# A change to a kernel

A Trainium2 kernel in raw Bass. Each change is traced through the code before it is run; then its result is given, and at the end why.

## The inputs

From the reference program:

~~~python
kernel_name = 'mk_sandwich_d2_jaxref_r8_0da542'
~~~

The reference program's inputs, by name, type and shape:

~~~text
L0_attn_x: float32 [8, 512, 128]
L0_attn_Wq: float32 [128, 1024]
L0_attn_Wk: float32 [128, 256]
L0_attn_Wv: float32 [128, 256]
L0_attn_Wo: float32 [1024, 128]
L0_ffn_shared_w1: float32 [512, 128]
L0_ffn_shared_b1: float32 [512]
L0_ffn_shared_w2: float32 [128, 512]
L0_ffn_shared_b2: float32 [128]
L0_ffn_router_w: float32 [8, 128]
L0_ffn_router_b: float32 [8]
L0_ffn_spec_w1: float32 [8, 512, 128]
L0_ffn_spec_b1: float32 [8, 512]
L0_ffn_spec_w2: float32 [8, 128, 512]
L0_ffn_spec_b2: float32 [8, 128]
L1_attn_w_Q: float32 [128, 128]
L1_attn_w_K: float32 [128, 128]
L1_attn_w_V: float32 [128, 128]
L1_ffn_rW1: float32 [128, 256]
L1_ffn_rb1: float32 [256]
L1_ffn_rW2: float32 [256, 4]
L1_ffn_rb2: float32 [4]
L1_ffn_We1: float32 [4, 128, 512]
L1_ffn_be1: float32 [4, 512]
L1_ffn_We2: float32 [4, 512, 128]
L1_ffn_be2: float32 [4, 128]
~~~

## The kernel

This version passes the check below. Parts that the changes do not touch are left out, as marked.

~~~python
import math
from contextlib import ExitStack
import concourse.bass as bass
from concourse import mybir
from concourse.alu_op_type import AluOpType as ALU
ACT = mybir.ActivationFunctionType
F32 = mybir.dt.float32
F32R = mybir.dt.float32r
BF16 = mybir.dt.bfloat16
AX_X = mybir.AxisListType.X
P = 128
NSEQ, T, C = 8, 512, 128
NB = T // P
H0, KV0, D0 = 16, 4, 64
HALF = D0 // 2
NG = H0 // 4
H1, D1 = 16, 8
E0, E1 = 8, 4
FF = 512
NF = FF // P
EPS = 1e-5
BIG = 1e30
UNITS = H0 * NB
# ... lines 24 to 31 left out
RING = 3
PAIRBANK = [0, 6, 4, 0, 0]
YBANK, YLAST = 7, 6
SBANK = 3
QKBANK, VBANK = 0, 2
GROUPS = 4
# ... lines 38 to 60 stand in the diff
        order.append(body[used])
        used += 1
    while ("bias", 0, 0) not in body[:used]:
        order.append(body[used])
        used += 1
    rest, at = body[used:], 0
    for v in range(PAIRS):
        order.append(("max", v, 0))
# ... lines 69 to 75 stand in the diff
        top = [base]
        def size(shape, dt):
# ... lines 78 to 81 left out
        def sb(name, shape, dt=F32):
            t = nc.alloc_sbuf_tensor_at(name, shape, dt, offset=top[0])
            top[0] += size(shape, dt)
            return t
# ... lines 86 to 89 left out
        def sub(reg, name, shape, dt=F32):
            t = nc.alloc_sbuf_tensor_at(name, shape, dt, offset=reg[0])
            reg[0] += size(shape, dt)
            assert reg[0] <= reg[1], name
            return t
        def sem(name):
            return ctx.enter_context(nc.semaphore(name))
        ps = ctx.enter_context(nc.psum_tensor("ps", [P, 8, 512], F32))
# ... lines 98 to 102 left out
        ident, identb, maskb = sb("ident", [P, P]), sb("identb", [P, P], BF16), sb("maskb", [P, P], BF16)
        f0w1, f0b1 = sb("f0w1", [P, E0 + 1, FF]), sb("f0b1", [P, E0 + 1, NF])
        f0w2, f0b2 = sb("f0w2", [P, E0 + 1, NF, C]), sb("f0b2", [E0 + 1, C])
        r0w, r0b = sb("r0w", [P, E0]), sb("r0b", [P, E0])
        w1q, w1k, w1v = sb("w1q", [P, P]), sb("w1k", [P, P]), sb("w1v", [P, P])
        f1w1, f1b1 = sb("f1w1", [P, E1, FF]), sb("f1b1", [P, E1, NF])
        f1w2, f1b2 = sb("f1w2", [P, E1, NF, C]), sb("f1b2", [E1, C])
        r1w1, r1b1 = sb("r1w1", [P, 2 * P]), sb("r1b1", [P, 2])
        r1w2, r1b2 = sb("r1w2", [P, 2, E1]), sb("r1b2", [P, E1])
        ranks = sb("ranks", [P, E0])
        neghalf = sb("neghalf", [P, NB])
        euler = sb("euler", [P, NB * E0])
        x0, x1, x2, x3 = (sb(f"x{i}", [P, NB, C]) for i in range(4))
# ... lines 116 to 127 stand in the diff
        qst, kst = sub(r_k, "qst", [P, HQ, T], F32R), sub(r_k, "kst", [P, HQ, T], F32R)
        r_h = region(16)
        hi = nc.alloc_sbuf_tensor_at("hi", [P, 2, 2, T], F32R, offset=r_h[0])
        lo = nc.alloc_sbuf_tensor_at("lo", [P, 2, 2, T], F32R, offset=r_h[0] + 8192)
        r_t = region(16)
        hid0 = nc.alloc_sbuf_tensor_at("hid0", [P, NF, T], F32, offset=r_t[0] + 8192)
        yt = nc.alloc_sbuf_tensor_at("yt", [P, H0 // 2, T], F32, offset=r_t[0])
        tmp = nc.alloc_sbuf_tensor_at("tmp", [P, NB, C], F32, offset=r_t[0])
        t12 = sub(r_t, "t12", [P, 2, T])
        t34 = sub(r_t, "t34", [P, 2, T])
        r_p = region(25)
        hid = [hid0,
               nc.alloc_sbuf_tensor_at("hid1", [P, NF, T], F32, offset=r_p[0] + 16384)]
# ... lines 141 to 147 left out
        combt = nc.alloc_sbuf_tensor_at("combt", [E0 + 1, T], F32, offset=top[0])
        mrow = nc.alloc_sbuf_tensor_at("mrow", [P, T], F32R, offset=top[0])
        top[0] += 4 * T
        sel, turn = sb("sel", [P, 4, P], F32R), sb("turn", [P, HQ, P], F32R)
        nmw = sb("nmw", [P, NB, GROUPS, 32], F32R)
        nm = sb("nm", [P, 8])
        sums, rsum = sb("sums", [P, 2, NB]), sb("rsum", [P, 2, NB])
        r_s = [top[0], top[0] + 800]
        rt = {k: nc.alloc_sbuf_tensor_at("rt_" + k, [P, NB, E0 + 1], F32, offset=r_s[0] + 160 * n)
              for n, k in enumerate(("lg", "eq", "oh1", "msk", "ex"))}
        nm1 = sub(r_s, "nm1", [P, NB, GROUPS, HQ])
        rc1 = sub(r_s, "rc1", [P, NB * H1])
        top[0] += 800
        rt["comb"] = sb("comb", [P, NB, E0 + 1])
        rm = sb("rm", [P, 4, NB])
        assert top[0] <= nc.sbuf_usable_end, (top[0], nc.sbuf_usable_end)
        rotated = nc.dram_tensor("rotated", [1 + NG, 2, P, 2, T], F32).ap()
        s_w = sem("s_w"); s_comb1 = sem("s_comb1"); s_const = sem("s_const"); s_wscaled = sem("s_wscaled")
        s_wf = sem("s_wf"); s_ident = sem("s_ident")
        a_in = sem("a_in")
        stats = {k: sem("stats_" + k) for k in ("ai", "ao", "bi", "bo", "ci", "co", "di", "do")}
        rs_ready = {k: sem("rs_" + k) for k in ("ai", "ao", "bi", "bo", "ci", "co", "di", "do")}
        xn_ready = {k: sem("xn_" + k) for k in "abcd"}
        xt_ps = {k: sem("xtps_" + k) for k in "abcd"}
        xt_ready = {k: sem("xt_" + k) for k in "abcd"}
        res_done = {k: sem("res_" + k) for k in "abcd"}
        chain = {k: sem("chain_" + k) for k in "abcdz"}
        pch = {k: sem("pch_" + k) for k in ("ai", "ao", "bi", "bo", "ci", "co", "di", "do", "rope")}
        a_pair_ps = sem("a_pair_ps"); a_pair_act = sem("a_pair_act"); a_t12 = sem("a_t12")
        a_oa = sem("a_oa"); a_ob = sem("a_ob"); a_hi = sem("a_hi"); a_lo = sem("a_lo")
        a_v_ps = sem("a_v_ps"); a_v = sem("a_v")
        a_scr = sem("a_scr")
        a_kst = sem("a_kst"); a_qst = [sem(f"a_qst{g}") for g in range(NG)]
        a_s = sem("a_s"); a_nm = sem("a_nm"); a_exp = sem("a_exp")
        a_rs = sem("a_rs"); a_pn = sem("a_pn"); a_tr = sem("a_tr"); a_pt = sem("a_pt")
        a_y_ps = sem("a_y_ps"); a_yt = sem("a_yt")
        a_pt_first = sem("a_pt_first")
        a_o_ps = sem("a_o_ps")
        c_qk_ps = sem("c_qk_ps"); c_v_ps = sem("c_v_ps"); c_v = sem("c_v")
        c_hi = sem("c_hi"); c_lo = sem("c_lo"); c_stack_ps = sem("c_stack_ps")
        c_qst = sem("c_qst"); c_kst = sem("c_kst"); s_sel = sem("s_sel")
        c_s1 = sem("c_s1"); c_nm = sem("c_nm")
        c_nmp = sem("c_nmp"); c_mt_ps = sem("c_mt_ps"); c_mrow = sem("c_mrow")
        c_s2 = sem("c_s2"); c_exp = sem("c_exp")
        c_pv = sem("c_pv"); c_z = sem("c_z")
        c_x3 = sem("c_x3"); c_zt = sem("c_zt"); c_att = sem("c_att")
# ... lines 194 to 202 stand in the diff
        FFN = {"b": dict(n=E0 + 1, routed=E0, w1=f0w1, b1=f0b1, w2=f0w2, b2=f0b2, rb=r0b),
               "d": dict(n=E1, routed=E1, w1=f1w1, b1=f1b1, w2=f1w2, b2=f1b2, rb=r1b2)}
        def xt_bank(k, b):
            if k == "a" or k == "c" and isinstance(b, int) and b == NSEQ - 1:
                return 5
# ... lines 208 to 213 stand in the diff
            return YLAST if e == n - 1 or parted and e == n - 2 else YBANK
        FIRST = (("wka", wka), ("wkb", wkb), ("wv0", wv0), ("cos", cos), ("sin", sin),
# ... lines 216 to 220 left out
        x_dram, out_dram = io["x"], io["out"]
        block = ctx.enter_context(nc.Block())
        @block.sync
        def _(sp):
            sp.dma_start(x0[:], x_dram[0]).then_inc(a_in, 16)
# ... lines 226 to 241 stand in the diff
                        if p == 0:
                            swapped = slice(HALF * ((r + 2) % 4), HALF * ((r + 2) % 4) + HALF)
                            sp.dma_start(ks1[rows, :, :].bitcast(F32), src).then_inc(a_kst, 16)
# ... lines 245 to 256 stand in the diff
            pool.memset(nmw[:].bitcast(F32), 0.0).then_inc(s_const, 1)
            pool.dma_start(r1b2[:], io["r1b2"]).then_inc(pool_dma, 16)
            pool.memset(vs[:, :, :, D1:D1 + 1], 1.0).then_inc(s_const, 1)
            pool.memset(euler[:], math.e).then_inc(s_const, 1)
            for e in range(E0):
                pool.memset(ranks[:, e:e + 1], float(E0 - e)).then_inc(s_const, 1)
            pool.memset(sel[:].bitcast(F32), 0.0).then_inc(s_const, 1)
            pool.wait_ge(s_const, 5 + E0)
            pool.wait_ge(s_ident, 16)
            one = x3[:, 0, 0:32]
            pool.tensor_tensor(one, ident[:, 0:32], ident[:, 32:64], ALU.add).then_inc(s_const, 1)
            pool.wait_ge(s_const, 6 + E0)
            pool.tensor_tensor(one, one, ident[:, 64:96], ALU.add).then_inc(s_const, 1)
            pool.wait_ge(s_const, 7 + E0)
            pool.tensor_tensor(one, one, ident[:, 96:128], ALU.add).then_inc(s_const, 1)
            pool.wait_ge(s_const, 8 + E0)
# ... lines 273 to 276 left out
            for hq in range(HQ):
                pool.tensor_tensor(turn[:, hq, :], one[:, 2 * hq:2 * hq + 1].broadcast_to([P, P]),
                                   one[:, 2 * hq + 1:2 * hq + 2].broadcast_to([P, P]), ALU.add).then_inc(s_sel, 1)
            def norm_scale(which, b):
                for h, half in enumerate(HALVES):
                    pool.wait_ge(stats[which], 2 * b + h + 1)
                    pool.nop(nofuse=True)
                    pool.tensor_scalar(rstd[:, half], mv[:, half, 1], EPS, None, ALU.add).then_inc(pch[which], 1)
# ... lines 285 to 287 left out
            def a_rope(b, start, end):
                for p in range(start, end):
                    pool.wait_ge(a_pair_act, 5 * b + p + 1)
                    if p > 0:
                        pool.wait_ge(a_ob, 5 * b + p)
                    pool.tensor_tensor(t34[:, 0, :], rab[:, p % 2, 0, :], sin[:], ALU.mult)
                    pool.tensor_tensor(t34[:, 1, :], rab[:, p % 2, 1, :], cos[:], ALU.mult).then_inc(pch["rope"], 1)
                    pool.wait_ge(pch["rope"], 5 * b + p + 1)
                    if p > 1:
                        pool.wait_ge(a_hi, 5 * b + p - 1)
                        pool.wait_ge(a_lo, 5 * b + p - 1)
                    pool.tensor_tensor(oab[:, p % 2, 1, :], t34[:, 0, :], t34[:, 1, :], ALU.add).then_inc(a_ob, 1)
            def c_residual(b):
                pool.wait_ge(pool_dma, 16 * b + 16)
                pool.wait_ge(res_done["b"], b + 1)
                pool.nop(nofuse=True)
                pool.tensor_copy(x3[:], x2[:]).then_inc(c_x3, 1)
            def out(b):
                pool.wait_ge(res_done["d"], b + 1)
                pool.dma_start(out_dram[b], x3[:]).then_inc(pool_dma, 16)
            def routing(k, b):
# ... lines 309 to 314 left out
                pool.tensor_tensor(rt["ex"][:, :, 0:r], euler[:, 0:NB * r].rearrange("p (t e) -> p t e", e=r),
                                   rt["lg"][:, :, 0:r], ALU.pow).then_inc(f_ex[k], 1)
# ... lines 317 to 365 left out
        def _(pe):
# ... lines 367 to 372 left out
            def a_pair(b, p, between=None):
                if p == 0:
                    pe.wait_ge(xt_ready["a"], b + 1)
# ... lines 376 to 391 left out
            def a_scores(b, h):
# ... lines 393 to 398 left out
                for i in range(NB):
                    u = NB * h + i
                    n = P * (i + 1)
                    if u >= 4:
                        pe.wait_ge(a_exp, UNITS * b + u - 3)
# ... lines 404 to 410 left out
            def a_main(b, k=None, n=None):
# ... lines 412 to 432 left out
                def project(pairs):
                    for t in range(NB):
                        for j in pairs:
                            last = pe.matmul(ps[:, t, 0:C], yt[:, j, t * P:t * P + P], wo[:, j, :],
# ... lines 437 to 439 left out
                for s in range(1, H0 + 3):
# ... lines 441 to 443 left out
                    if s >= 3 and s % 2:
                        pe.wait_ge(a_pt, H0 * b + 2 * j + 1)
# ... lines 446 to 458 stand in the diff
                        pe.wait_ge(a_exp, UNITS * b + UNITS)
                        project(range(2))
# ... lines 461 to 470 left out
            def c_project(b):
                pe.wait_ge(xt_ready["c"], b + 1)
# ... lines 473 to 480 left out
            def c_stacks(b, u):
# ... lines 482 to 493 left out
                pe.matmul(ps[:, u % 3, :], sel[rows, 2 * keys, :], chi[rows, keys, :], start=True, stop=False)
                pe.matmul(ps[:, u % 3, :], sel[rows, 2 * keys + 1, :], clo[rows, keys, :], start=False,
                          stop=True).then_inc(c_stack_ps, 1)
            def c_max_scores(k, b, c, v):
                i, hq, gp = v // 8, v // 2 % HQ, v % 2
                if v % 2 == 0 and v < 8:
                    pe.wait_ge(c_qst, HQ * c + hq + 1)
                    pe.wait_ge(c_kst, HQ * c + hq + 1)
# ... lines 502 to 509 stand in the diff
                    rows = slice(64 * gp + 32 * g, 64 * gp + 32 * g + 32)
                    last = pe.matmul(ps[:, 2 * gp + g, :], qst[rows, hq, i * P:i * P + P], kst[rows, hq, :],
                                     start=True, stop=True)
                last.then_inc(c_s1, 1)
            def c_turn(b):
                pe.wait_ge(c_nmp, b + 1)
                pe.nop(nofuse=True)
                for t in range(NB):
                    last = pe.transpose(ps[:, SBANK, t * P:t * P + P],
                                        nmw[:, t].bitcast(F32).rearrange("p g s -> p (g s)"), ident[:])
                last.then_inc(c_mt_ps, 1)
            def c_main(b, k, n, following):
                def scores(w):
                    hg, kb, gp = w // 8, (w // 2) % 4, w % 2
# ... lines 524 to 527 left out
                    for g in range(2):
                        rows = slice(64 * gp + 32 * g, 64 * gp + 32 * g + 32)
                        pe.matmul(ps[:, 2 * (w % 3) + g, :], kst[rows, hg, kb * P:kb * P + P], qst[rows, hg, :],
                                  start=True, stop=False)
                    for g in range(2):
                        rows = slice(64 * gp + 32 * g, 64 * gp + 32 * g + 32)
                        last = pe.matmul(ps[:, 2 * (w % 3) + g, :], turn[rows, hg, :], mrow[rows, :],
                                         start=False, stop=True)
                    last.then_inc(c_s2, 1)
# ... lines 537 to 544 stand in the diff
                        last = pe.matmul(ps[32 * g:32 * g + D1 + 1, 6 + hg % 2, :], vs[:, kb, 4 * hg + g, :],
                                         pt1[:, (2 * y + g // 2) % 4, g % 2, :],
                                         start=(kb == 0), stop=(kb == NB - 1), skip_group_check=True)
                    last.then_inc(c_pv, 1)
                for y in range(16 + 1):
                    if y < 16:
                        scores(2 * y)
                        scores(2 * y + 1)
# ... lines 553 to 558 stand in the diff
                pe.wait_ge(c_z, 4 * b + 4)
                for i in range(NB):
                    for hg in range(4):
                        last = pe.transpose(ps[:, 4 + i, hg * P:hg * P + P], zt[:, hg, i * P:i * P + P], ident[:])
                last.then_inc(c_zt, 1)
# ... lines 564 to 584 stand in the diff
                    for t in range(NB):
                        last = pe.transpose(ps[0:n, SBANK, t * P:t * P + P], rt["comb"][:, t, 0:n], ident[:])
# ... lines 587 to 596 stand in the diff
                    last = pe.matmul(ps[:, SBANK, t * E0:t * E0 + E0], xt_tile("b", b)[:, t * P:t * P + P], r0w[:],
                                     start=True, stop=True)
                last.then_inc(f_rps["b"], 1)
            def d_router(b):
                pe.wait_ge(xt_ready["d"], b + 1)
# ... lines 602 to 604 left out
            def d_logits(b, pieces):
                piece("d", b, *pieces[0])
                pe.wait_ge(d_rh, 2 * b + 2)
                for t in range(NB):
                    for f in range(2):
                        last = pe.matmul(ps[:, SBANK, t * E1:t * E1 + E1], rh[:, f, t * P:t * P + P],
                                         r1w2[:, f, :], start=(f == 0), stop=(f == 1))
                    if t == 1:
                        piece("d", b, *pieces[1])
                last.then_inc(f_rps["d"], 1)
            def phase_a(a, k, n):
# ... lines 616 to 623 left out
                pieces = beside_attention(k, FFN[k]["n"])[0]
                if k == "d":
                    d_router(n)
                    d_logits(n, pieces)
                else:
                    b_router(n)
                    for what, e, m in pieces[:2]:
                        piece(k, n, what, e, m)
                for what, e, m in pieces[2:NF]:
                    piece(k, n, what, e, m)
                a_pair(a, NG)
                for what, e, m in pieces[NF:-NB]:
                    piece(k, n, what, e, m)
                a_scores(a, 0)
                for what, e, m in pieces[-NB:]:
# ... lines 639 to 645 stand in the diff
                        c_max_scores(k, b, c, e)
                    elif what == "turn":
                        c_turn(c)
                    elif what != "split":
                        piece(k, b, what, e, m)
                c_main(c, k, b, following)
            def bridge(a, d):
                after = beside_attention("d", E1)[1] if d is not None else []
                for what, e, m in after[:NF - 1]:
                    piece("d", d, what, e, m)
                to_channels("c", a - 1)
                for what, e, m in after[NF - 1:]:
                    piece("d", d, what, e, m)
                pe.wait_ge(res_done["a"], a + 1)
                c_project(a - 1)
# ... lines 661 to 673 stand in the diff
                c_project_keys(c)
# ... lines 675 to 681 stand in the diff
            pe.wait_ge(s_w, 16 * len(FIRST))
            for p in range(1 + NG):
# ... lines 684 to 689 left out
            with pe.Fori(1, NSEQ - 1) as i:
                phase_b(i, i - 1, ("a", i + 1))
                pe.wait_ge(xt_ready["a"], i + 2)
# ... lines 693 to 696 left out
            pe.wait_ge(xt_ready["c"], NSEQ)
            c_out(NSEQ - 2)
            phase_end(NSEQ - 2, NSEQ - 1)
# ... lines 700 to 708 stand in the diff
                act.wait_ge(xt_ps[k], b + 1)
                act.activation(xt_tile(k, b)[:], ps[:, xt_bank(k, b), :], ACT.Copy).then_inc(xt_ready[k], 1)
# ... lines 711 to 727 left out
            def a_main(b):
                def softmax(h):
                    for i in range(NB):
                        u = NB * h + i
                        n = P * (i + 1)
                        act.wait_ge(a_nm, UNITS * b + u + 1)
                        if i == 0 and h >= 2:
                            act.wait_ge(a_tr, H0 * b + h - 1)
                        act.activation(pb[:, h % 2, SEG[i]:SEG[i] + n], ps[:, u % 4, 0:n], ACT.Exp,
                                       bias=nm[:, u % 8:u % 8 + 1],
                                       accum_out=sums[:, h % 2, i:i + 1]).then_inc(a_exp, 1)
# ... lines 739 to 754 left out
            def c_high(b):
                act.wait_ge(c_qk_ps, b + 1)
                act.activation(chi[:], ps[:, QKBANK:QKBANK + 2, :], ACT.Copy).then_inc(c_hi, 1)
# ... lines 758 to 768 left out
            def piece(k, b, what, e, m):
                g = FFN[k]
                n = g["n"]
                if what == "up":
                    u = NF * e + m
                    act.wait_ge(f_h[k], NF * n * b + u + 1)
                    if m == 0 and e >= 2:
# ... lines 776 to 782 stand in the diff
            def d_router(b):
                for f in range(2):
                    act.wait_ge(d_rh_ps, 2 * b + f + 1)
                    act.activation(rh[:, f, :], ps[:, RHBANK + f, :], ACT.Gelu, bias=r1b1[:, f:f + 1]).then_inc(d_rh, 1)
            def rope(a):
                for p in range(1 + NG):
# ... lines 789 to 791 left out
                a_high(a, NG)
            def phase_a(a, k, n):
# ... lines 794 to 802 left out
                ups = [(e, m) for what, e, m in beside_attention(k, FFN[k]["n"])[0] if what == "up"]
# ... lines 804 to 814 left out
                for e, m in ups[2 * NF + 2:]:
                    piece(k, n, "up", e, m)
                a_main(a)
            def bridge(a, d):
                if d is not None:
                    act.activation(nm[:], nm[:], ACT.Gelu)
                    for what, e, m in beside_attention("d", E1)[1]:
                        if what == "up":
                            piece("d", d, what, e, m)
                copy_channels("c", a - 1)
                c_high(a - 1)
# ... lines 826 to 834 stand in the diff
                        act.activation(qst[:, e // 2, :], ps[:, e % 3, :], ACT.Copy).then_inc(c_qst, 1)
                    elif what in ("up", "weights"):
                        piece(k, b, what, e, m)
# ... lines 838 to 858 left out
            d_router(NSEQ - 2)
# ... lines 860 to 866 stand in the diff
            CH = {"a": 2 + 4, "b": 2 + 16 + 4, "c": 2 + 1, "z": 1 + 4, "d": 2 + 15 + 4}
            done = {}
            def link(k, b, ins):
                done[k] += 1
                ins.then_inc(chain[k], 1)
                dve.wait_ge(chain[k], CH[k] * b + done[k])
            def norm_stats(k, which, b, src):
                for half in HALVES:
                    for t in range(NB)[half]:
                        if which == "ao":
                            dve.wait_ge(a_o_ps, NB * b + t + 1)
                            dve.nop(nofuse=True)
                        last = dve.bn_stats(st[:, t, :], src(t))
                    link(k, b, last)
                    dve.nop(nofuse=True)
                    for t in range(NB)[half]:
                        last = dve.bn_aggr(mv[:, t, :], st[:, t, :])
                    last.then_inc(stats[which], 1)
            def norm_in_stats(k, b):
                done[k] = 0
                if k == "a":
                    dve.wait_ge(a_in, 16 * b + 16)
                else:
                    dve.wait_ge(res_done["abcd"["abcd".index(k) - 1]], b + 1)
# ... lines 891 to 903 left out
            def norm_out_scale(k, b, src, into, old, new, own=None):
                own = own or k
                for h, half in enumerate(HALVES):
                    dve.wait_ge(rs_ready[k + "o"], 2 * b + h + 1)
                    for t in range(NB)[half]:
                        last = dve.tensor_scalar(into[:, t, :], src(t), mv[:, t, 0:1], rstd[:, t:t + 1],
                                                 ALU.subtract, ALU.mult)
                    link(own, b, last)
                    last = dve.tensor_tensor(new[:, half], old[:, half], into[:, half], ALU.add)
                last.then_inc(res_done[k], 1)
                assert done[own] == CH[own], (own, done[own])
            def a_rotate(b, p):
# ... lines 916 to 919 left out
                dve.tensor_tensor(t12[:, 1, :], rab[:, p % 2, 1, :], sin[:], ALU.mult).then_inc(a_t12, 1)
# ... lines 921 to 931 left out
            def a_maxima(b, h, blocks):
                for u in [NB * h + i for i in blocks]:
                    dve.wait_ge(a_s, UNITS * b + u + 1)
                    dve.tensor_reduce(nm[:, u % 8:u % 8 + 1], ps[:, u % 4, 0:P * (u % NB + 1)], AX_X, ALU.max,
                                      negate=True).then_inc(a_nm, 1)
            def a_normalise(b, h):
                dve.wait_ge(a_exp, UNITS * b + NB * h + NB)
# ... lines 939 to 982 left out
            def c_main(b, k, n):
                for hg in range(4):
                    dve.wait_ge(c_pv, 16 * b + 4 * hg + 4)
                    dve.tensor_copy(zt[:, hg, :], ps[:, 6 + hg % 2, :]).then_inc(c_z, 1)
# ... lines 987 to 990 left out
            def c_out(b):
# ... lines 992 to 996 left out
                dve.tensor_tensor(zt[:, 0, :].rearrange("p (n d) -> p n d", d=D1), z[:, :, 0:D1],
                                  rc1[:].unsqueeze(2).broadcast_to([P, NB * H1, D1]), ALU.mult).then_inc(c_att, 1)
# ... lines 999 to 1035 left out
            def routing_weights(k, b):
                r = FFN[k]["routed"]
                oh1, msk, ex, comb = (rt[x][:, :, 0:r] for x in ("oh1", "msk", "ex", "comb"))
                if k == "b":
# ... lines 1040 to 1044 left out
                    link(k, b, dve.tensor_tensor(oh1, oh1, wide(1, r), ALU.mult))
                    link(k, b, dve.tensor_tensor(msk, msk, wide(3, r), ALU.mult))
                    dve.tensor_tensor(comb, oh1, msk, ALU.add).then_inc(f_comb[k], 1)
                else:
                    link(k, b, dve.tensor_tensor(msk, msk, oh1, ALU.add))
                    dve.wait_ge(f_ex[k], b + 1)
                    link(k, b, dve.tensor_tensor(msk, msk, ex, ALU.mult))
                    link(k, b, dve.tensor_reduce(rm[:, 0, :], ex, AX_X, ALU.add))
                    link(k, b, dve.reciprocal(rm[:, 1, :], rm[:, 0, :]))
                    dve.tensor_tensor(comb, msk, wide(1, r), ALU.mult).then_inc(f_comb[k], 1)
            def routing(k, b):
                routing_select(k, b)
# ... lines 1057 to 1082 stand in the diff
                    if p >= 1:
                        a_low(a, p - 1)
                a_low(a, NG)
            def phase_a(a, k, n, c):
# ... lines 1087 to 1100 left out
                pieces = beside_attention(k, FFN[k]["n"])[0]
                second = pieces.index(("down", 1, 0))
                for what, e, m in pieces[:second]:
                    piece(k, n, what, e, m)
                a_low(a, 4)
                for what, e, m in pieces[second:-NB]:
                    piece(k, n, what, e, m)
                a_maxima(a, 0, range(NB))
                a_normalise(a, 0)
                for what, e, m in pieces[-NB:]:
                    piece(k, n, what, e, m)
                if k == "b":
# ... lines 1113 to 1119 stand in the diff
                        c_max(c, e)
                    elif what == "split":
                        c_max_split(c)
# ... lines 1123 to 1143 stand in the diff
                b_out(b)
                c_main(c, k, n)
            dve.memset(rt["comb"][:, :, E0:E0 + 1], 1.0).then_inc(s_comb1, 1)
            dve.wait_ge(s_comb1, 1)
            dve.wait_ge(s_const, 4 + E0)
# ... lines 1149 to 1172 left out
            d_out(NSEQ - 2)
            c_main(NSEQ - 1, None, None)
# ... lines 1175 to 1181 stand in the diff
    import numpy as np
    import concourse.bacc as bacc
# ... lines 1184 to 1187 left out
    wq = v["L0_attn_Wq"].reshape(C, NG, 4, HALF, 2)
    wk = v["L0_attn_Wk"].reshape(C, KV0, HALF, 2)
    w1 = np.concatenate([v["L0_ffn_spec_w1"], v["L0_ffn_shared_w1"][None]])
    b1 = np.concatenate([v["L0_ffn_spec_b1"], v["L0_ffn_shared_b1"][None]])
    w2 = np.concatenate([v["L0_ffn_spec_w2"], v["L0_ffn_shared_w2"][None]])
    b2 = np.concatenate([v["L0_ffn_spec_b2"], v["L0_ffn_shared_b2"][None]])
# ... lines 1194 to 1216 left out
    io = {k: nc.dram_tensor(k, a.shape, mybir.dt.from_np(a.dtype), kind="ExternalInput").ap()
          for k, a in arrays.items()}
    io["out"] = nc.dram_tensor("out", (NSEQ, P, NB, C), F32, kind="ExternalOutput").ap()
# ... lines 1220 to 1222 left out
~~~

## The check

Each version is built for the chip and then run in the instruction-level simulator with its race detector on. The run must end, and the outputs must be finite and agree with the reference within bounds. A version can fail by a data race, a semaphore race, a deadlock, NaN or inf, wrong values, a read of memory that it has not written, or a refusal by the build. The simulator fills memory that was never written with NaN and refuses most reads of bytes that still belong to an earlier tile.

## Change 1, to the kernel above

~~~diff
--- before.py
+++ after.py
@@ -38,23 +38,25 @@
 HQ = H1 // GROUPS
 PAIRS = NB * H1 // 2
 STACKS = 2 * HQ
-def expert_pieces(n):
+SLOTS = 4
+def expert_pieces(k, n):
     ups = {e: [("up", e, f) for f in range(NF)] for e in range(n)}
-    downs = {e: [("down", e, t) for t in range(NB)] for e in range(n)}
+    downs = {e: [("down", e, f) for f in range(NF)] for e in range(n)}
     order = ups[0] + ups[1]
-    order += downs[0][:-1] + [("weights", 0, 0)] + ups[2][:1] + [("bias", 0, 0)] + downs[0][-1:] + ups[2][1:]
+    order += [("weights", 0, 0)] + downs[0] + [("bias", 0, 0)] + ups[2]
     for e in range(1, n):
         order += downs[e]
         if e + 2 < n:
             order += ups[e + 2]
     return order
 def beside_attention(k, n):
-    pieces = expert_pieces(n)
+    pieces = expert_pieces(k, n)
     after = [p for p in pieces if k == "d" and p[1] == n - 1 and p[0] in ("up", "down")]
     return [p for p in pieces if p not in after], after
-def interleave(n):
-    pieces = expert_pieces(n)
-    head, body, tail = pieces[:NF], pieces[NF:-2 * NB], pieces[-2 * NB:]
+def interleave(k, n):
+    pieces = expert_pieces(k, n)
+    head = pieces[:pieces.index(("weights", 0, 0)) + 1]
+    body, tail = pieces[len(head):-2 * NF], pieces[-2 * NF:]
     order, used = list(head), 0
     for u in range(STACKS):
         order.append(("stack", u, 0))
@@ -69,7 +71,7 @@
         while at < len(rest) * (v + 1) // PAIRS:
             order.append(rest[at])
             at += 1
-    return order + [("split", 0, 0)] + tail[:NB // 2] + [("turn", 0, 0)] + tail[NB // 2:]
+    return order + [("split", 0, 0)] + tail[:NF // 2] + [("turn", 0, 0)] + tail[NF // 2:]
 def sandwich_kernel(nc, io):
     with ExitStack() as ctx:
         base = (nc.sbuf_base + 63) // 64 * 64
@@ -116,12 +118,14 @@
         xn = sb("xn", [P, NB, C])
         xta, xtb = sb("xta", [P, T]), sb("xtb", [P, T])
         st, mv, rstd = sb("st", [P, NB, 6]), sb("mv", [P, NB, 2]), sb("rstd", [P, NB])
-        acc = sb("acc", [P, NB, C])
+        acc = sb("acc", [P, T])
         r_q = region(32)
         qs = nc.alloc_sbuf_tensor_at("qs", [P, H0, T], F32R, offset=r_q[0])
+        chi = nc.alloc_sbuf_tensor_at("chi", [P, 2, T], F32R, offset=r_q[0])
+        clo = nc.alloc_sbuf_tensor_at("clo", [P, 2, T], F32R, offset=r_q[0] + 4096)
         pt1 = sub(r_q, "pt1", [P, 4, 2, T])
         zt = sub(r_q, "zt", [P, 4, T])
-        chi, clo = sub(r_q, "chi", [P, 2, T], F32R), sub(r_q, "clo", [P, 2, T], F32R)
+        combb = sub(r_q, "combb", [P, SLOTS, T])
         r_k = region(16)
         ks1 = nc.alloc_sbuf_tensor_at("ks1", [P, KV0, T], F32R, offset=r_k[0])
         ks2 = nc.alloc_sbuf_tensor_at("ks2", [P, KV0, T], F32R, offset=r_k[0] + 8192)
@@ -194,9 +198,11 @@
         f_rps = {k: sem("rps_" + k) for k in "bd"}; f_lm = {k: sem("lm_" + k) for k in "bd"}
         f_ex = {k: sem("ex_" + k) for k in "bd"}; f_comb = {k: sem("comb_" + k) for k in "bd"}
         f_ctps = {k: sem("ctps_" + k) for k in "bd"}; f_ct = {k: sem("ct_" + k) for k in "bd"}
-        f_bias_ps = {k: sem("biasps_" + k) for k in "bd"}; f_bias = {k: sem("bias_" + k) for k in "bd"}
+        f_bias_ps = {k: sem("biasps_" + k) for k in "bd"}
         f_h = {k: sem("h_" + k) for k in "bd"}; f_g = {k: sem("g_" + k) for k in "bd"}
         f_y = {k: sem("y_" + k) for k in "bd"}; f_acc = {k: sem("acc_" + k) for k in "bd"}
+        f_mul = {k: sem("mul_" + k) for k in "bd"}; f_turned = {k: sem("turned_" + k) for k in "bd"}
+        f_spread = {k: [sem(f"spread_{k}{n}") for n in range(SLOTS)] for k in "bd"}
         d_rh_ps = sem("d_rh_ps"); d_rh = sem("d_rh")
         pool_dma = sem("pool_dma")
         SRC = {"a": x0, "b": x1, "c": x2, "d": x3}
@@ -208,6 +214,8 @@
             return YBANK if k == "c" else SBANK
         def xt_tile(k, b):
             return xtb if k in ("c", "d") or isinstance(b, int) and b == 0 and k == "b" else xta
+        def weight_row(k, e):
+            return e if k == "d" else (e - 1) % (E0 + 1)
         def y_bank(k, b, e):
             n = FFN[k]["n"]
             parted = k == "d" and not isinstance(b, int)
@@ -226,16 +234,33 @@
             sp.dma_start(ident[:], io["ident"]).then_inc(s_ident, 16)
             for name, dst in FIRST:
                 sp.dma_start(dst[:], io[name]).then_inc(s_w, 16)
-            def a_rope(b):
-                if not (isinstance(b, int) and b == 0):
-                    sp.wait_ge(res_done["a"], b)
-                    sp.dma_start(x0[:], x_dram[b]).then_inc(a_in, 16)
-                for p in range(1 + NG):
+            def spread_b(b, experts):
+                if experts[0] == 0:
+                    sp.wait_ge(f_ct["b"], b + 1)
+                for e in experts:
+                    if e >= SLOTS:
+                        sp.wait_ge(f_acc["b"], (E0 + 1) * b + e - SLOTS + 2)
+                    sp.dma_start(combb[:, e % SLOTS, :],
+                                 combt[e:e + 1, :].broadcast_to([P, T])).then_inc(f_spread["b"][e % SLOTS], 16)
+            def spread_d(b, experts):
+                if experts[0] == 0:
+                    sp.wait_ge(f_ct["d"], b + 1)
+                for e in experts:
+                    sp.dma_start(combb[:, e, :], combt[e:e + 1, :].broadcast_to([P, T])).then_inc(f_spread["d"][e], 16)
+            def next_x(b):
+                sp.wait_ge(res_done["a"], b)
+                sp.dma_start(x0[:], x_dram[b]).then_inc(a_in, 16)
+            def a_rope(b, start, end):
+                for p in range(start, end):
                     sp.wait_ge(a_hi, 5 * b + p + 1)
                     sp.dma_start(rotated[p, 0], hi[:, p % 2].bitcast(F32)).then_inc(a_scr, 16)
                     sp.wait_ge(a_lo, 5 * b + p + 1)
                     sp.dma_start(rotated[p, 1], lo[:, p % 2].bitcast(F32)).then_inc(a_scr, 16)
                     sp.wait_ge(a_scr, 160 * b + 32 * p + 32)
+                    if p == NG and not isinstance(b, int):
+                        sp.wait_ge(f_acc["d"], E1 * (b - 2) + E1 - 1)
+                    if p == NG and isinstance(b, int) and b == 1:
+                        sp.wait_ge(f_acc["b"], E0 + 1)
                     for r in range(4):
                         src = rotated[p, r // 2, :, r % 2, :].rearrange("(h j) t -> j h t", j=HALF)
                         rows = slice(HALF * r, HALF * r + HALF)
@@ -245,12 +270,26 @@
                             sp.dma_start(ks2[swapped, :, :].bitcast(F32), src).then_inc(a_kst, 16)
                         else:
                             sp.dma_start(qs[rows, 4 * (p - 1):4 * p, :].bitcast(F32), src).then_inc(a_qst[p - 1], 16)
-            a_rope(0)
+            a_rope(0, 0, 1 + NG)
             for name, dst in LATER:
                 sp.dma_start(dst[:], io[name]).then_inc(s_wf, 16)
-            a_rope(1)
+            next_x(1)
+            a_rope(1, 0, 3)
+            spread_b(0, range(SLOTS))
+            a_rope(1, 3, NG)
+            spread_b(0, range(SLOTS, E0))
+            a_rope(1, NG, 1 + NG)
             with sp.Fori(1, NSEQ - 1) as i:
-                a_rope(i + 1)
+                next_x(i + 1)
+                spread_b(i, range(E0))
+                a_rope(i + 1, 0, 3)
+                spread_d(i - 1, range(E1 - 1))
+                a_rope(i + 1, 3, 1 + NG)
+                sp.wait_ge(a_exp, UNITS * (i + 2))
+                spread_d(i - 1, range(E1 - 1, E1))
+            spread_b(NSEQ - 1, range(E0))
+            spread_d(NSEQ - 2, range(E1))
+            spread_d(NSEQ - 1, range(E1))
         @block.gpsimd
         def _(pool):
             pool.memset(neghalf[:], -0.5).then_inc(s_const, 1)
@@ -446,13 +485,16 @@
                         pe.wait_ge(a_pt_first, (H0 // 2) * b + j + 1)
                         if j > 0:
                             pe.wait_ge(a_yt, (H0 // 2) * b + j)
+                        if j == 0 and k == "b":
+                            pe.wait_ge(res_done["b"], n + 1)
                         weighted_values(j, (0, 3))
                     if s >= 3 and s % 2 == 0:
                         pe.wait_ge(a_pt, H0 * b + 2 * j + 2)
                         weighted_values(j, (1, 2)).then_inc(a_y_ps, 1)
-                    if s == 1 and k is not None:
-                        experts = FFN[k]["n"]
-                        pe.wait_ge(f_acc[k], experts * n + (experts - 1 if k == "d" else experts))
+                    if s == 1 and k == "d":
+                        pe.wait_ge(f_acc[k], E1 * n + E1 - 1)
+                    if s == 1 and k == "b":
+                        turn_sum(k, n)
                     if s == H0:
                         if isinstance(b, int) and b == 0:
                             pe.wait_ge(s_wf, 16 * len(LATER))
@@ -502,8 +544,10 @@
                 if v == 0:
                     pe.wait_ge(c_qst, HQ * c + HQ)
                     pe.wait_ge(c_kst, HQ * c + HQ)
-                if v == 1:
-                    pe.wait_ge(f_bias[k], b + 1)
+                if v == 1 and k == "b":
+                    pe.wait_ge(f_ct[k], b + 1)
+                if v == 1 and k == "d":
+                    pe.wait_ge(f_acc[k], E1 * b + 1)
                 if v >= 2:
                     pe.wait_ge(c_nm, PAIRS * c + v - 1)
                 for g in range(2):
@@ -537,8 +581,8 @@
                 def weighted_values(y):
                     hg, kb = y // 4, y % 4
                     pe.wait_ge(c_exp, 32 * b + 2 * y + 2)
-                    if kb == 0 and hg == 0:
-                        pe.wait_ge(f_acc[k], FFN[k]["n"] * n + FFN[k]["n"])
+                    if kb == 0 and hg == 1:
+                        pe.wait_ge(res_done[k], n + 1)
                     if kb == 0 and hg >= 2:
                         pe.wait_ge(c_z, 4 * b + hg - 1)
                     for g in range(4):
@@ -553,6 +597,8 @@
                     if y == 16 and following is not None:
                         pe.wait_ge(c_exp, 32 * b + 30)
                         to_channels(*following)
+                    if y == 1:
+                        turn_sum(k, n)
                     if y >= 1:
                         weighted_values(y - 1)
             def c_out(b):
@@ -564,21 +610,22 @@
             def piece(k, b, what, e, m):
                 g = FFN[k]
                 n = g["n"]
+                w = weight_row(k, e)
                 if what == "up":
                     u = NF * e + m
                     if u >= RING:
                         pe.wait_ge(f_g[k], NF * n * b + u - RING + 1)
-                    pe.matmul(ps[:, 4 + u % RING, :], g["w1"][:, e, m * P:m * P + P], xt_tile(k, b)[:],
+                    pe.matmul(ps[:, 4 + u % RING, :], g["w1"][:, w, m * P:m * P + P], xt_tile(k, b)[:],
                               start=True, stop=True).then_inc(f_h[k], 1)
                 if what == "down":
-                    if m == 0:
-                        pe.wait_ge(f_g[k], NF * n * b + NF * e + NF)
-                        if e >= 1 and y_bank(k, b, e) == YBANK:
-                            pe.wait_ge(f_acc[k], n * b + e)
-                    for f in range(NF):
-                        last = pe.matmul(ps[:, y_bank(k, b, e), m * P:m * P + P], hid[e % 2][:, f, m * P:m * P + P],
-                                         g["w2"][:, e, f, :], start=(f == 0), stop=(f == NF - 1))
-                    if m == NB - 1:
+                    pe.wait_ge(f_g[k], NF * n * b + NF * e + m + 1)
+                    if m == 0 and e == 1 and k == "b":
+                        pe.wait_ge(f_acc[k], n * b + 1)
+                    elif m == 0 and e >= 1 and y_bank(k, b, e) == YBANK:
+                        pe.wait_ge(f_mul[k], g["routed"] * b + (e if k == "d" else e - 1))
+                    last = pe.matmul(ps[:, y_bank(k, b, e), :], g["w2"][:, w, m, :], hid[e % 2][:, m, :],
+                                     start=(m == 0), stop=(m == NF - 1 and w < E0))
+                    if m == NF - 1:
                         last.then_inc(f_y[k], 1)
                 if what == "weights":
                     pe.wait_ge(f_comb[k], b + 1)
@@ -587,10 +634,13 @@
                     last.then_inc(f_ctps[k], 1)
                 if what == "bias":
                     pe.wait_ge(f_ct[k], b + 1)
-                    for t in range(NB):
-                        last = pe.matmul(ps[:, SBANK, t * P:t * P + P], combt[0:n, t * P:t * P + P],
-                                         g["b2"][0:n, :], start=True, stop=True)
-                    last.then_inc(f_bias_ps[k], 1)
+                    pe.matmul(ps[:, YBANK if k == "b" else SBANK, :], g["b2"][0:n, :], combt[0:n, :],
+                              start=(k == "d"), stop=True).then_inc(f_bias_ps[k], 1)
+            def turn_sum(k, b):
+                pe.wait_ge(f_acc[k], FFN[k]["n"] * b + FFN[k]["n"])
+                for t in range(NB):
+                    last = pe.transpose(ps[:, YBANK, t * P:t * P + P], acc[:, t * P:t * P + P], ident[:])
+                last.then_inc(f_turned[k], 1)
             def b_router(b):
                 pe.wait_ge(xt_ready["b"], b + 1)
                 for t in range(NB):
@@ -639,7 +689,7 @@
                     piece(k, n, what, e, m)
                 a_main(a, k, n)
             def experts_and_attention(k, b, c, done, following):
-                for what, e, m in interleave(FFN[k]["n"])[done:]:
+                for what, e, m in interleave(k, FFN[k]["n"])[done:]:
                     if what == "stack":
                         c_stacks(c, e)
                     elif what == "max":
@@ -661,13 +711,13 @@
                 c_project_keys(a - 1)
                 to_channels("b", a)
                 c_project_values(a - 1)
+                pe.wait_ge(xt_ready["b"], a + 1)
+                for what, e, m in expert_pieces("b", E0 + 1)[:2]:
+                    piece("b", a, what, e, m)
+                b_router(a)
                 if d is not None:
-                    pe.wait_ge(f_acc["d"], E1 * d + E1)
+                    turn_sum("d", d)
             def phase_b(b, c, following):
-                pe.wait_ge(xt_ready["b"], b + 1)
-                for what, e, m in expert_pieces(E0 + 1)[:2]:
-                    piece("b", b, what, e, m)
-                b_router(b)
                 experts_and_attention("b", b, c, 2, following)
             def phase_end(d, c):
                 c_project(c)
@@ -675,7 +725,7 @@
                 c_project_values(c)
                 to_channels("d", d)
                 d_router(d)
-                d_logits(d, expert_pieces(E1))
+                d_logits(d, expert_pieces("d", E1))
                 experts_and_attention("d", d, c, 2, None)
             pe.wait_ge(s_ident, 16)
             to_channels("a", 0)
@@ -700,9 +750,10 @@
             c_out(NSEQ - 1)
             to_channels("d", NSEQ - 1)
             d_router(NSEQ - 1)
-            d_logits(NSEQ - 1, expert_pieces(E1))
-            for what, e, m in expert_pieces(E1)[2:]:
+            d_logits(NSEQ - 1, expert_pieces("d", E1))
+            for what, e, m in expert_pieces("d", E1)[2:]:
                 piece("d", NSEQ - 1, what, e, m)
+            turn_sum("d", NSEQ - 1)
         @block.scalar
         def _(act):
             def copy_channels(k, b):
@@ -776,7 +827,7 @@
                         act.wait_ge(f_y[k], n * b + e - 1)
                     act.activation(hid[e % 2][:, m, :], ps[:, 4 + u % RING, :],
                                    ACT.Gelu_apprx_tanh if k == "b" else ACT.Gelu,
-                                   bias=g["b1"][:, e, m:m + 1]).then_inc(f_g[k], 1)
+                                   bias=g["b1"][:, weight_row(k, e), m:m + 1]).then_inc(f_g[k], 1)
                 if what == "weights":
                     act.wait_ge(f_ctps[k], b + 1)
                     act.activation(combt[0:n, :], ps[0:n, SBANK, :], ACT.Copy).then_inc(f_ct[k], 1)
@@ -826,9 +877,11 @@
                 copy_channels("b", a)
                 c_values(a - 1)
             def experts_and_attention(k, b, c):
-                for what, e, m in interleave(FFN[k]["n"]):
+                for what, e, m in interleave(k, FFN[k]["n"]):
                     if what == "turn":
                         act.wait_ge(c_mt_ps, c + 1)
+                        for slot in range(SLOTS):
+                            act.wait_ge(f_spread[k][slot], 16 * (2 * b + 2 if k == "b" else b + 1))
                         act.activation(mrow[:], ps[:, SBANK, :], ACT.Copy).then_inc(c_mrow, 1)
                     elif what == "stack" and e % 2 == 0:
                         act.wait_ge(c_stack_ps, STACKS * c + e + 1)
@@ -860,7 +913,7 @@
             experts_and_attention("d", NSEQ - 2, NSEQ - 1)
             copy_channels("d", NSEQ - 1)
             d_router(NSEQ - 1)
-            for what, e, m in expert_pieces(E1):
+            for what, e, m in expert_pieces("d", E1):
                 piece("d", NSEQ - 1, what, e, m)
         @block.vector
         def _(dve):
@@ -1057,26 +1110,33 @@
                 routing_weights(k, b)
             def piece(k, b, what, e, m):
                 n = FFN[k]["n"]
-                if what == "bias":
-                    dve.wait_ge(f_comb[k], b + 1)
+                row = weight_row(k, e)
+                slot = row % SLOTS
+                if what == "bias" and k == "b":
+                    dve.wait_ge(f_y[k], n * b + 1)
                     dve.wait_ge(f_bias_ps[k], b + 1)
-                    dve.tensor_copy(acc[:].rearrange("p t c -> p (t c)"), ps[:, SBANK, :]).then_inc(f_bias[k], 1)
-                    dve.wait_ge(f_bias[k], b + 1)
-                if what == "down" and m == NB - 1:
+                    dve.tensor_copy(acc[:], ps[:, YBANK, :]).then_inc(f_acc[k], 1)
+                if what == "down" and m == NF - 1 and row < FFN[k]["routed"]:
                     dve.wait_ge(f_y[k], n * b + e + 1)
-                    if e > 0:
+                    dve.wait_ge(f_spread[k][slot], 16 * (2 * b + row // SLOTS + 1 if k == "b" else b + 1))
+                    dve.tensor_tensor(combb[:, slot, :], ps[:, y_bank(k, b, e), :], combb[:, slot, :],
+                                      ALU.mult).then_inc(f_mul[k], 1)
+                    dve.wait_ge(f_mul[k], FFN[k]["routed"] * b + row + 1)
+                    if e == 0:
+                        dve.wait_ge(f_bias_ps[k], b + 1)
+                        dve.tensor_tensor(acc[:], ps[:, SBANK, :], combb[:, slot, :], ALU.add).then_inc(f_acc[k], 1)
+                    else:
                         dve.wait_ge(f_acc[k], n * b + e)
-                    for t in range(NB):
-                        last = dve.scalar_tensor_tensor(out=acc[:, t, :], in0=ps[:, y_bank(k, b, e), t * P:t * P + P],
-                                                        scalar=rt["comb"][:, t, e:e + 1], in1=acc[:, t, :],
-                                                        op0=ALU.mult, op1=ALU.add)
-                    last.then_inc(f_acc[k], 1)
+                        dve.tensor_tensor(acc[:], acc[:], combb[:, slot, :], ALU.add).then_inc(f_acc[k], 1)
+            by_token = acc[:].rearrange("p (t c) -> p t c", c=C)
+            def summed(t):
+                return ps[:, YBANK, t * P:t * P + P]
             def b_out(b):
-                dve.wait_ge(f_acc["b"], (E0 + 1) * b + E0 + 1)
-                norm_stats("b", "bo", b, lambda t: acc[:, t, :])
+                dve.wait_ge(f_turned["b"], b + 1)
+                norm_stats("b", "bo", b, summed)
                 if not (isinstance(b, int) and b == 0):
                     dve.wait_ge(c_x3, b)
-                norm_out_scale("b", b, lambda t: acc[:, t, :], acc, x1, x2)
+                norm_out_scale("b", b, summed, by_token, x1, x2)
             def rope(a):
                 for p in range(1 + NG):
                     a_rotate(a, p)
@@ -1113,7 +1173,7 @@
                     b_out(n)
                 a_main(a, c)
             def experts_and_attention(k, b, c):
-                for what, e, m in interleave(FFN[k]["n"]):
+                for what, e, m in interleave(k, FFN[k]["n"]):
                     if what == "stack" and e % 2 == 1:
                         c_stack(c, e)
                     elif what == "max":
@@ -1123,21 +1183,19 @@
                     elif what in ("bias", "down"):
                         piece(k, b, what, e, m)
             def d_out(b):
-                dve.wait_ge(f_acc["d"], E1 * b + E1)
-                norm_stats("d", "do", b, lambda t: acc[:, t, :])
-                norm_out_scale("d", b, lambda t: acc[:, t, :], acc, x3, x3)
+                dve.wait_ge(f_turned["d"], b + 1)
+                norm_stats("d", "do", b, summed)
+                norm_out_scale("d", b, summed, by_token, x3, x3)
             def bridge(a, d):
                 a_out(a)
                 norm_in("b", a)
                 if d is not None:
                     for what, e, m in beside_attention("d", E1)[1]:
                         piece("d", d, what, e, m)
-                    dve.wait_ge(f_acc["d"], E1 * d + E1)
-                    norm_stats("d", "do", d, lambda t: acc[:, t, :])
                 c_split(a - 1)
                 routing_select("b", a)
                 if d is not None:
-                    norm_out_scale("d", d, lambda t: acc[:, t, :], acc, x3, x3)
+                    d_out(d)
                 routing_weights("b", a)
             def phase_b(b, c, k, n):
                 experts_and_attention("b", b, c)
@@ -1175,7 +1233,7 @@
             c_out(NSEQ - 1)
             norm_in("d", NSEQ - 1)
             routing("d", NSEQ - 1)
-            for what, e, m in expert_pieces(E1):
+            for what, e, m in expert_pieces("d", E1):
                 piece("d", NSEQ - 1, what, e, m)
             d_out(NSEQ - 1)
 def kernel(**inputs):
~~~

### Trace

1. The hunks in order.
- Piece order: `downs` run over `f`, shared expert first; `weights` precedes `downs[0]`, `bias` follows it. `interleave` takes a tail of `2 * NF`.
- SBUF: `acc` becomes `[P, T]`. `chi`/`clo` alias the start of `r_q`; `combb` (`[P, 4, T]`) takes the end.
- Semaphores: `f_bias` goes; `f_mul`, `f_turned`, `f_spread` arrive. `weight_row` is new.
- SP: broadcasts of `combt` rows, interleaved with `a_rope`, plus `f_acc` waits before p == NG.
- PE: `turn_sum`, moved waits in `a_main`, `c_max_scores` and `c_main`; `down` is now one `[P, 512]` matmul per f into `y_bank`, with new `f_g` and `f_mul` waits; `bias` goes to YBANK or SBANK.
- ACT: bias row by `weight_row`; `turn` waits on `f_spread`.
- DVE: multiply into `combb`, add into `acc`; `b_out` and `d_out` read PSUM bank YBANK.

2. Space in `r_q`. `pt1` is 4·2·512·4 = 16384 bytes, `zt` 8192, `combb` 4·512·4 = 8192: 32768 in all, exactly 32 KiB, so the assert in `sub` holds. `acc` keeps 2048 bytes. `combb` sits on `qs` heads 12 to 15, which only the p == 4 DMA writes.

3. Do the spread counts agree? E0 = 8, SLOTS = 4, so each slot is filled twice per b: rows 0 to 3, then 4 to 7. DVE waits `16 * (2 * b + row // SLOTS + 1)`. For b = 0, row 5: slot 1, 32, met by the second fill. For b = 1, row 0: 48, the third fill. For d, one fill per slot: `16 * (b + 1)`. `range(SLOTS, E0)` is range(4, 8), so `experts[0]` exists. The counts agree.

4. Is a slot refilled while it is read? `spread_b` for e = 4 waits `f_acc["b"] >= 9b + 2`. In b the copy of the shared sum gives 1 and row 0 gives 2, so row 0's add has finished. Row 7 waits for 9b + 5, row 3's add. Closed by that wait.

5. Can SP hang in the first trips? For b = 0: `a_rope(1, 0, 3)`, spread 0 to 3 after `f_ct`, p = 3, spread 4 to 7 against `f_acc`, then p = 4 after `f_acc["b"] >= 9`. PE's `a_scores(a, 0)` concerns the first head; the waits at its top are left out. DVE issues `a_low(a, 4)` before the `down 1` piece, and nothing printed for the b pieces waits for p = 4. No cycle is visible.

6. YBANK guards. `down` with e = 1 for b waits `f_acc >= 9b + 1`, after the copy out of bank 7. For e = 2 it waits `f_mul >= 8b + 1`, row 0's multiply, the only reader of that bank. For d, e = 1 waits `f_mul >= 4b + 1`. All three name the last reader. The shared expert's matmuls end with `stop` false and the bias matmul adds with `start` false in the same bank: one group.

7. Operands. The multiply takes one PSUM input and one SBUF input; so does the d form of the first add. The Trainium skill's page on PSUM allows VectorE at most one PSUM tensor input, so both are legal. Writes go to SBUF in fp32.

8. Next the bank of the last expert. `y_bank` returns `YLAST` for e == n - 1, and `YLAST` is 6. The up ring uses `ps[:, 4 + u % RING, :]` with RING = 3: banks 4, 5, 6. Bank 6 is therefore shared between up outputs and the last expert's down output. For b, n = 9, the last ups are u = 32 to 35: banks 6, 4, 5, 6. Up u = 35 (e = 8, m = 3) lies in bank 6 until ACT's Gelu reads it and raises `f_g` to 36b + 36.

9. What holds down e = 8, m = 0 back? The removed wait was `NF * n * b + NF * e + NF`, that is 36b + 36, which covered u = 35. The new wait is `NF * n * b + NF * e + m + 1` = 36b + 33: Gelu of u = 32 only. The issue of up 35 had already waited for `u - RING + 1` = 33, so the new wait adds nothing. The `f_mul` branch is skipped because the bank is not YBANK.

10. Does anything else order Gelu 35 before that matmul? The piece order ends with ups[8], downs[7], downs[8]. The matmuls of down 7 wait for `f_g` up to 36b + 32, and m = 0 for `f_mul >= 8b + 6`: row 5's multiply, which depends on down 6, not on Gelu 35. In `phase_a`, `a_scores(a, 0)` stands between down 7 and down 8; with u = 0 to 3 it takes no `a_exp` wait. Its first lines (393 to 398) are left out, but ACT's exponentials of this a, in `a_main(a)` after the loop `for e, m in ups[2 * NF + 2:]`, wait for the maxima of these very scores, so no exponential of this a can be needed. In `phase_b`, `split` and `turn` stand near; `c_turn` waits for `c_nmp`, fed by the maxima, and ACT's part of `turn` comes after the transposes. No ACT result later than Gelu 32 is awaited on this path.

11. So PE may write bank 6, all 128 partitions, with `start=True` while ACT has yet to read, or is reading, u = 35. The Trainium skill's PSUM page says two engines on one bank and quadrant at once is a collision that the hardware does not arbitrate; here the same bytes are also overwritten before use. Queues of different engines are ordered only by semaphores.

12. Is d the same? n = 4, last ups u = 12 to 15 in banks 4, 5, 6, 4. Down e = 3, m = 0 waits for 16b + 13, while u = 14 is in bank 6. In the loop `parted` puts e = 2 there too: u = 8 to 11 in banks 6, 4, 5, 6, and down e = 2, m = 0 waits for 16b + 9 while u = 11 is in bank 6. The hole repeats.

13. The remaining places briefly. The `hid` reads of each down are covered by f's own Gelu: `m + 1` is right for SBUF, and only the PSUM bank reuse lost its cover. The `turn` waits on all spreads before `mrow` overwrites `combt`, which shares its offset. `weighted_values` of hg = 1 uses bank 7 and waits for `res_done`, after the normalisation's reads of that bank.

14. Weighing: counts, space and operand rules hold in the printed lines. The unguarded write to bank 6 against the Gelu read is a missing edge on every trip, including the first b. A race detector should meet it first; wrong values would be the lesser form of the same fault. The forecast is a data race in PSUM.

Verdict before the run: it fails with a data race (chance of passing: 6 in 100).

### Result

The version was refused by the build.

~~~text
ValueError: Cannot broadcast partition dimension for SBTensorHandle or PSumTensorHandle
  line 1278, in kernel: sandwich_kernel(nc, io)
  line 231, in sandwich_kernel: @block.sync
  line 278, in _: spread_b(0, range(SLOTS))
  line 244, in spread_b: combt[e:e + 1, :].broadcast_to([P, T])).then_inc(f_spread["b"][e % SLOTS], 16)
~~~

## Trying a fix

The build refuses `combt[e:e + 1, :].broadcast_to([P, T])` in `spread_b`, reached from `spread_b(0, range(SLOTS))`: `combt` is an SBUF tensor, its first dimension is the partition, and one partition cannot be widened to 128. Change 1 added that source; `spread_d` holds the same slip. A repair must still put row e on all partitions under the same `f_spread` counts. A DRAM copy of the rows can be repeated in the source, as DRAM has no partition dimension. Its write needs its own completion wait. `f_ct` already follows DVE's waits on all earlier spreads, so rewriting the copy is ordered. Separately, steps 8 to 12 hold: a down into `YLAST` no longer waits for the last Gelu read of bank 6. That wait is restored for this bank only.

~~~diff
--- before.py
+++ after.py
@@ -167,4 +167,5 @@
         assert top[0] <= nc.sbuf_usable_end, (top[0], nc.sbuf_usable_end)
         rotated = nc.dram_tensor("rotated", [1 + NG, 2, P, 2, T], F32).ap()
+        comb_rows = nc.dram_tensor("comb_rows", [2, E0, T], F32).ap()
         s_w = sem("s_w"); s_comb1 = sem("s_comb1"); s_const = sem("s_const"); s_wscaled = sem("s_wscaled")
         s_wf = sem("s_wf"); s_ident = sem("s_ident")
@@ -204,4 +205,5 @@
         f_mul = {k: sem("mul_" + k) for k in "bd"}; f_turned = {k: sem("turned_" + k) for k in "bd"}
         f_spread = {k: [sem(f"spread_{k}{n}") for n in range(SLOTS)] for k in "bd"}
+        f_rows = {k: sem("rows_" + k) for k in "bd"}
         d_rh_ps = sem("d_rh_ps"); d_rh = sem("d_rh")
         pool_dma = sem("pool_dma")
@@ -238,14 +240,19 @@
                 if experts[0] == 0:
                     sp.wait_ge(f_ct["b"], b + 1)
+                    sp.dma_start(comb_rows[0, 0:E0, :], combt[0:E0, :]).then_inc(f_rows["b"], 16)
+                    sp.wait_ge(f_rows["b"], 16 * b + 16)
                 for e in experts:
                     if e >= SLOTS:
                         sp.wait_ge(f_acc["b"], (E0 + 1) * b + e - SLOTS + 2)
                     sp.dma_start(combb[:, e % SLOTS, :],
-                                 combt[e:e + 1, :].broadcast_to([P, T])).then_inc(f_spread["b"][e % SLOTS], 16)
+                                 comb_rows[0, e:e + 1, :].broadcast_to([P, T])).then_inc(f_spread["b"][e % SLOTS], 16)
             def spread_d(b, experts):
                 if experts[0] == 0:
                     sp.wait_ge(f_ct["d"], b + 1)
+                    sp.dma_start(comb_rows[1, 0:E1, :], combt[0:E1, :]).then_inc(f_rows["d"], 16)
+                    sp.wait_ge(f_rows["d"], 16 * b + 16)
                 for e in experts:
-                    sp.dma_start(combb[:, e, :], combt[e:e + 1, :].broadcast_to([P, T])).then_inc(f_spread["d"][e], 16)
+                    sp.dma_start(combb[:, e, :],
+                                 comb_rows[1, e:e + 1, :].broadcast_to([P, T])).then_inc(f_spread["d"][e], 16)
             def next_x(b):
                 sp.wait_ge(res_done["a"], b)
@@ -619,5 +626,6 @@
                               start=True, stop=True).then_inc(f_h[k], 1)
                 if what == "down":
-                    pe.wait_ge(f_g[k], NF * n * b + NF * e + m + 1)
+                    ready = NF if y_bank(k, b, e) == YLAST else m + 1
+                    pe.wait_ge(f_g[k], NF * n * b + NF * e + ready)
                     if m == 0 and e == 1 and k == "b":
                         pe.wait_ge(f_acc[k], n * b + 1)
~~~

The repeated source now lies in DRAM, and SP waits for each copy of the rows before it reads them, so the refusal should go. The copy is made once per sequence and kind, which fits `16 * b + 16`. No SBUF is added, and only two semaphores. The restored Gelu wait names matmuls that PE has already issued, so it closes no cycle. The large reordering around `combb`, bank 7 and the left-out Pool and DVE lines may still hide a race. Chance of passing: 66 in 100.

The patched version failed with a data race.

~~~text
PsumBankConflict: PSUM bank conflict (core 0): PE WRITE(ps) and the earlier DVE READ(ps) both use PSUM bank 3, partitions 0-31, and nothing orders them: the earlier instruction is DVE instruction #652 and engine PE is only synchronized with DVE instructions through #651. Two engines may not access one 2048-byte PSUM bank within the same 32-partition quadrant at the same time, reads included and whether or not their bytes overlap (here partitions 0-127 on DVE and 0-127 on PE): the bank is one single-ported RAM per partition and the hardware does not arbitrate. On trn2 the NEFF runs to completion and NRT reports TRAINIUM_NC_ERROR_TYPE_PSUM_COLLISION (NRT_EXEC_COMPLETED_WITH_ERR, code 1004), a colliding read can return corrupted data and a colliding Activation or DVE write is mostly dropped; measured for every pairing of a PE write, an Activation read or write and a DVE read or write in one block, clean across quadrants and across banks. Order the two with a semaphore wait, or put them on different banks. (neuron-cc's scheduler fences such pairs, in a pass concourse does not run; Tile s
~~~

### A second try, on top of the first

The run shows the refusal gone; a fault that it hid now shows. PE writes bank 3 on partitions 0 to 127 and nothing orders this after DVE instruction #652, which reads it: PE knows DVE only through #651; the message is cut after "Tile s". The pair that fits is row 0's multiply, which raises `f_mul`, and the d form of the first add, which reads `ps[:, SBANK, :]`. In `phase_a` for d, down e = 1 waits for `f_mul`, down e = 2 lies in `YLAST`, and `a_scores(a, 0)` likely writes bank 3 at u = 3, as readers use `u % 4`. The change replaced the old `f_acc` wait of down 1. PE must again see the add. Down 1 stands ahead of those scores, and the add follows the multiply, so one `f_acc` wait guards both banks.

~~~diff
--- before.py
+++ after.py
@@ -628,5 +628,5 @@
                     ready = NF if y_bank(k, b, e) == YLAST else m + 1
                     pe.wait_ge(f_g[k], NF * n * b + NF * e + ready)
-                    if m == 0 and e == 1 and k == "b":
+                    if m == 0 and e == 1:
                         pe.wait_ge(f_acc[k], n * b + 1)
                     elif m == 0 and e >= 1 and y_bank(k, b, e) == YBANK:
~~~

For d the first `f_acc` increment of each sequence is that add, so `n * b + 1` names it exactly. It needs only down 0, the bias matmul and the spread of row 0, all issued before or beside down 1, so no cycle appears. In the attention interleave `c_max_scores` waits for the same count anyway. For b nothing changes. Further races in bank 7, in `combb` or in the left-out lines remain possible. Chance of passing: 70 in 100.

The patched version passed the check.

The runs confirm that the builder accepts a DRAM row repeated over partitions, and that the last edit removes the bank 3 conflict; the patched version was not run on a chip. The patch cures both. That the later PE write is `a_scores` was a guess at left-out lines. Down 1 of d gives up running beside row 0's add. The restored Gelu wait was never tested alone, and gives up part of the last down's overlap with its Gelus.

## Why change 1 failed

The rule that stops the build comes from its message: the partition dimension of an SBUF or PSUM tensor cannot be broadcast. Before the change no line needed `combt` on all partitions: the bias matmul read it as it lay, and the expert shares were taken from `rt["comb"]` as a per-partition scalar. The DMA source is new with the change.

The first patched version then showed a second fault. The Trainium skill's PSUM page forbids two engines in one bank and quadrant at the same time, reads included, whatever bytes they touch. A PE wait on `f_mul` proves that row 0's multiply has read YBANK. It proves nothing of the add behind it, which for d reads the bias in `SBANK`. Before the change, DVE copied that bias into `acc` ahead of row 0's accumulation, and down 1 waited for `f_acc` at `n * b + e`, so PE was behind both reads. With `f_acc` at `n * b + 1` for d as well, it is again.

On a chip. The build refuses this version, so no program exists and nothing reaches a chip.

The trace in hindsight. Steps 3 and 5 counted the fills and waits of `spread_b`, and step 7 checked operands of the VectorE instructions. No step asked whether `combt[e:e + 1, :].broadcast_to([P, T])` is a legal source, so the forecast of a data race as the first outcome was wrong: the build stopped before any run. The printed code shows `combt` made by `alloc_sbuf_tensor_at`, and printed broadcasts such as `one[:, 2 * hq:2 * hq + 1].broadcast_to([P, P])` widen a free dimension. Step 14's statement that the operand rules hold in the printed lines is therefore false for this source.

Step 6 asked of down 1 who had last read its own bank, and rightly named the multiply. It did not ask which other reads the replaced `f_acc` wait had covered. Step 13 took the reuse of bank 6 for the whole loss, and bank 3 was missed.

Steps 8 to 12 found a further fault in bank 6, which no run showed. In the patched version the wait ends in `NF` wherever `y_bank` gives `YLAST`, for b and d alike.

To carry over. When a change adds a DMA that broadcasts, check which memory its source lies in and which dimension grows: this builder refuses to widen the partition dimension of an SBUF or PSUM tensor, while a DRAM row was accepted. When a wait is moved to an earlier signal, list every read that the old one covered, in every bank, not only the bank written next.
